# A change to a kernel

A Trainium2 kernel in raw Bass. Each change is traced through the code before it is run; then its result is given, and at the end why.

## The inputs

From the reference program:

~~~python
kernel_name = 'mk_decoder_preln_d1_seqx_r8_de60f3'
~~~

The reference program's inputs, by name, type and shape:

~~~text
x: float32 [8, 128, 256]
ctx_512: float32 [8, 128, 64]
L0_attn_Wq: float32 [256, 2048]
L0_attn_Wk: float32 [256, 2048]
L0_attn_Wv: float32 [256, 2048]
L0_attn_Wo: float32 [2048, 256]
L0_attn_betas: float32 [1, 16, 1, 128]
L0_xattn_Wq: float32 [256, 256]
L0_xattn_Wkv_expand: float32 [512, 64]
L0_xattn_Wout: float32 [256, 256]
L0_ffn_gate_kernel: float32 [256, 8]
L0_ffn_w0_kernel: float32 [8, 256, 512]
L0_ffn_w1_kernel: float32 [8, 256, 512]
L0_ffn_wo_kernel: float32 [8, 512, 256]
~~~

## The kernel

This version passes the check below. Parts that the changes do not touch are left out, as marked.

~~~python
from contextlib import ExitStack
import concourse.bass as bass
from concourse import mybir
F32 = mybir.dt.float32
F32R = mybir.dt.float32r
BF16 = mybir.dt.bfloat16
I32 = mybir.dt.int32
U32 = mybir.dt.uint32
ALU = mybir.AluOpType
ACT = mybir.ActivationFunctionType
AX = mybir.AxisListType
P = 128
BANK = 512
B, S, D = 8, 128, 256
KD = D // P
H, DK, SEG = 16, 128, 64
HB = 4
HALVES = B // HB
TOK = HB * S
GH = 4
NG = H // GH
NH, NGRP = HALVES * H, HALVES * NG
LN_EPS = 1e-5
MASKED = -3.0e38
ATT_SCALE = 1.0 / float(DK) ** 0.5
class Core:
    def __init__(self, nc, ctx):
        self.nc, self.ctx = nc, ctx
        self.psum = ctx.enter_context(nc.psum_tensor("psum", [P, 8 * BANK], F32))
        self.bank = [self.psum[:, i * BANK:(i + 1) * BANK] for i in range(8)]
# ... lines 31 to 34 left out
    def sb(self, name, shape, dt, ctx=None):
        return (ctx or self.ctx).enter_context(self.nc.sbuf_tensor(name, shape, dt))
    def sem(self, name):
        return self.ctx.enter_context(self.nc.semaphore(name))
def wait_past(eng, sem, value):
    if not isinstance(value, int) or value > 0:
        eng.wait_ge(sem, value)
class Head:
    def __init__(self, half, first, loop=None):
        turns = loop if loop is not None else 0
        self.half, self.j, self.looped = half, first % GH, loop is not None
        self.h = turns * GH + first
        self.n = turns * GH + (first + half * H)
        self.pair = turns * (GH // 2) + (first + half * H) // 2
        self.group = turns + (first + half * H) // GH
    def at(self, half, h):
        return not self.looped and self.half == half and self.h == h
def head_steps(eng, step):
    for half in range(HALVES):
        step(Head(half, 0))
        with eng.Fori(0, NG - 1) as turn:
            for first in range(1, 1 + GH):
                step(Head(half, first, turn))
        for h in range(H - 3, H):
            step(Head(half, h))
def attention_phase(c, x, betas, wqk, wv, wo, beta_dram):
    nc = c.nc
    phase = ExitStack()
    def sb(name, shape, dt):
        return c.sb(name, shape, dt, phase)
# ... lines 65 to 69 left out
    xt_hi = sb("a_xt_hi", [P, KD, B * S], F32R)
    xt_lo = sb("a_xt_lo", [P, KD, B * S], F32R)
    qk_raw = sb("a_qk_raw", [P, 2, 2 * KD * DK], F32)
    qk_hi = sb("a_qk_hi", [P, 2, 2 * KD * DK], F32R)
    qk_lo = sb("a_qk_lo", [P, 2, 2 * KD * DK], F32R)
    wo_sb = sb("a_wo", [P, H, D], F32)
    wv_raw = sb("a_wv_raw", [P, KD, GH * DK], F32)
    wv_hi = sb("a_wv_hi", [P, KD, GH * DK], F32R)
    wv_lo = sb("a_wv_lo", [P, KD, GH * DK], F32R)
    gate_in = sb("a_gate_in", [H, DK], F32)
    gate_exp = sb("a_gate_exp", [H, 2, DK], F32)
    gate = sb("a_gate", [H, 2, DK], F32)
    gate_x = sb("a_gate_x", [P, H * DK], F32)
    gate_y = sb("a_gate_y", [P, H * DK], F32)
    v_x = sb("a_v_x", [P, HB, GH * DK], F32)
    v_y = sb("a_v_y", [P, HB, GH * DK], F32)
    qk = sb("a_qk", [P, 2 * TOK + SEG], F32)
    relu_neg = sb("a_relu_neg", [P, 2, HB, SEG], F32)
    exp_neg = sb("a_exp_neg", [P, 2, HB, SEG], F32)
# ... lines 89 to 95 left out
    weights_t = sb("a_weights_t", [P, HB, S], F32)
    att = sb("a_att", [P, H, HB * 2, H, SEG // H], F32)
# ... lines 98 to 103 left out
    lin_ps = c.bank[3][:, 0:HB * (SEG + 1)].rearrange("p (b t) -> p b t", b=HB)
    t_ps = c.bank[4][:, :].rearrange("p (b s) -> p b s", b=HB)
    att_ps = c.bank[5][:, :].rearrange("p (b s) -> p b s", b=HB)
    o_ps = [c.bank[6], c.bank[7]]
    sem = c.sem
    x_loaded = [sem(f"x_loaded{i}") for i in range(HALVES)]
    gate_loaded, gate_exped, gate_made, gate_stored = (sem(f"gate_{s}") for s in ("loaded", "exped", "made", "stored"))
# ... lines 111 to 113 left out
    xt_done, xt_hi_ready, xt_lo_ready = sem("xt_done"), sem("xt_hi_ready"), sem("xt_lo_ready")
    qk_loaded = [sem(f"qk_loaded{i}") for i in range(2)]
    wo_loaded = sem("wo_loaded")
    wv_loaded = sem("wv_loaded")
    qk_hi_ready, qk_lo_ready = sem("qk_hi_ready"), sem("qk_lo_ready")
    wv_hi_ready, wv_lo_ready = sem("wv_hi_ready"), sem("wv_lo_ready")
    proj_done, qk_ready = sem("proj_done"), sem("qk_ready")
# ... lines 121 to 125 left out
    att_done, att_ready = sem("att_done"), sem("att_ready")
    v_done, v_ready = sem("v_done"), sem("v_ready")
    out_done, x_added = sem("out_done"), sem("x_added")
    with nc.Block() as block:
        @block.sync
        def _(sp):
            xv = x.rearrange("b s d -> s b d")
            def load_qk(h, slot):
                sp.dma_start(qk_raw[:, slot, :], wqk[bass.ds(h, 1)].rearrange("a p n -> (a p) n")).then_inc(qk_loaded[slot], 16)
            def load_wv(g):
                sp.dma_start(wv_raw[:, :, :], wv[bass.ds(g, 1)].rearrange("a p (k n) -> (a p) k n", k=KD)).then_inc(wv_loaded, 16)
            sp.dma_start(c.x_sb[:, 0:HB, :], xv[:, 0:HB, :]).then_inc(x_loaded[0], 16)
            sp.dma_start(c.x_sb[:, HB:B, :], xv[:, HB:B, :]).then_inc(x_loaded[1], 16)
            load_qk(0, 0)
            load_wv(0)
            load_qk(1, 1)
            sp.dma_start(wo_sb[:, :, :], wo.rearrange("h v n -> v h n")).then_inc(wo_loaded, 16)
            def step(s):
                if s.half < HALVES - 1 or s.looped or s.h < H - 2:
                    ahead = s.h + 2 if s.looped else (s.h + 2) % H
                    sp.wait_ge(qk_lo_ready, s.n + 1)
                    load_qk(ahead, s.j % 2)
                if s.j == 1 and not s.at(HALVES - 1, H - 3):
                    sp.wait_ge(wv_lo_ready, s.group + 1)
                    load_wv(s.group - s.half * NG + 1 if s.looped else (s.group + 1) % NG)
            head_steps(sp, step)
        @block.gpsimd
        def _(pool):
# ... lines 154 to 171 left out
            beta_rows = beta_dram.rearrange("a h v -> a (h v)")
            pool.dma_start(gate_x[0:SEG, :], beta_rows[0:1, :].to_broadcast([SEG, H * DK])).then_inc(gate_spread, 16)
            pool.dma_start(gate_x[SEG:P, :], beta_rows[1:2, :].to_broadcast([SEG, H * DK])).then_inc(gate_spread, 16)
            pool.dma_start(gate_y[:, :], beta_rows[1:2, :].to_broadcast([P, H * DK])).then_inc(gate_spread, 16)
            def split_qk(n, slot):
                pool.wait_ge(qk_hi_ready, n + 1)
                pool.tensor_tensor(qk_lo[:, slot, :], qk_raw[:, slot, :], qk_hi[:, slot, :], ALU.subtract).then_inc(qk_lo_ready, 1)
            def split_wv(group):
                pool.wait_ge(wv_hi_ready, group + 1)
                pool.tensor_tensor(wv_lo[:, :, :], wv_raw[:, :, :], wv_hi[:, :, :], ALU.subtract).then_inc(wv_lo_ready, 1)
            split_qk(0, 0)
            split_wv(0)
            split_qk(1, 1)
            def step(s):
                if s.half < HALVES - 1 or s.looped or s.h < H - 2:
                    split_qk(s.n + 2, s.j % 2)
                if s.j == 2 and not s.at(HALVES - 1, H - 2):
                    split_wv(s.group + 1)
            head_steps(pool, step)
        @block.scalar
        def _(act):
            act.wait_ge(gate_loaded, 16)
            act.activation(gate_exp[:, 0, :], gate_in[:, :], ACT.Exp, scale=-1.0).then_inc(gate_exped, 1)
            act.activation(gate_exp[:, 1, :], gate_in[:, :], ACT.Exp).then_inc(gate_exped, 1)
            act.wait_ge(var_ready, 1)
            act.wait_ge(consts_ready, 1)
            act.activation(std[:, :], meanvar[:, :, 1], ACT.Sqrt, bias=c.eps[:, :]).then_inc(std_ready, 1)
            def split_qk(n, pair, slot):
                act.wait_ge(qk_loaded[slot], pair * 16 + 16)
                act.activation(qk_hi[:, slot, :], qk_raw[:, slot, :], ACT.Copy).then_inc(qk_hi_ready, 1)
            def split_wv(group):
                act.wait_ge(wv_loaded, group * 16 + 16)
                act.activation(wv_hi[:, :, :], wv_raw[:, :, :], ACT.Copy).then_inc(wv_hi_ready, 1)
            def evacuate_qk(n):
                act.wait_ge(proj_done, n * 2 + 1)
                act.activation(qk[:, 0:TOK], q_ps[:, :], ACT.Copy).then_inc(qk_ready, 1)
                act.wait_ge(proj_done, n * 2 + 2)
                act.activation(qk[:, TOK + SEG:2 * TOK + SEG], k_ps[:, :], ACT.Copy).then_inc(qk_ready, 1)
                act.wait_ge(qk_ready, n * 2 + 2)
                act.activation(relu_neg[:, :, :, :], linear_in, ACT.Relu, scale=-1.0).then_inc(relu_ready, 1)
                act.wait_ge(relu_ready, n + 1)
                act.activation(exp_neg[:, :, :, :], relu_neg[:, :, :, :], ACT.Exp, scale=-1.0).then_inc(expneg_ready, 1)
            def transposed_x(half):
                for k in range(KD):
                    act.wait_ge(xt_done, half * KD + k + 1)
                    act.activation(xt_hi[:, k, half * TOK:(half + 1) * TOK], c.bank[4 + k][:, :], ACT.Copy).then_inc(xt_hi_ready, 1)
            split_qk(0, 0, 0)
            split_wv(0)
            transposed_x(0)
            split_qk(1, 0, 1)
            evacuate_qk(0)
            transposed_x(1)
            def step(s):
                act.wait_ge(shifted_ready, s.n + 1)
                act.activation(probs[:, :, :], shifted[:, :, :], ACT.Exp, scale=ATT_SCALE).then_inc(probs_ready, 1)
                if s.half < HALVES - 1 or s.looped or s.h < H - 2:
                    split_qk(s.n + 2, s.pair + 1, s.j % 2)
                if not s.at(HALVES - 1, H - 1):
                    evacuate_qk(s.n + 1)
                act.wait_ge(att_done, s.n + 1)
                if s.at(1, 0):
                    act.wait_ge(out_done, HB)
                act.activation(att[:, :, :, bass.ds(s.h, 1), :].rearrange("p c g h q -> p (h g) q c"),
                               att_ps.rearrange("p b (g q c) -> p (b g) q c", g=2, c=H), ACT.Copy).then_inc(att_ready, 1)
                if s.j == 2 and not s.at(HALVES - 1, H - 2):
                    act.wait_ge(v_done, s.group * HB + HB)
                    split_wv(s.group + 1)
            head_steps(act, step)
        @block.vector
        def _(dve):
            dve.memset(sigma[:, :, :, :], 1.0 / DK).then_inc(fills_ready, 1)
            dve.memset(sums[:, :, :], 1.0).then_inc(fills_ready, 1)
            dve.memset(weights[:, :, :, :], 0.0).then_inc(fills_ready, 1)
            dve.wait_ge(gate_exped, 2)
            dve.tensor_scalar(gate_exp[:, :, :], gate_exp[:, :, :], 1.0, None, ALU.add).then_inc(gate_made, 1)
            dve.wait_ge(gate_made, 1)
            dve.reciprocal(gate[:, :, :], gate_exp[:, :, :]).then_inc(gate_made, 1)
# ... lines 249 to 259 left out
            def normalise(half):
                for b in range(half * HB, (half + 1) * HB):
                    dve.tensor_scalar(xn[:, b, :], c.x_sb[:, b, :], meanvar[:, b, 0:1], rstd[:, b:b + 1],
                                      ALU.subtract, ALU.mult).then_inc(xn_ready, 1)
            def transposed_x(half):
                for k in range(KD):
                    dve.wait_ge(xt_hi_ready, half * KD + k + 1)
                    hi = xt_hi[:, k, half * TOK:(half + 1) * TOK]
                    dve.tensor_tensor(xt_lo[:, k, half * TOK:(half + 1) * TOK], c.bank[4 + k][:, :], hi,
                                      ALU.subtract).then_inc(xt_lo_ready, 1)
            def sigma_of(n):
                dve.wait_ge(expneg_ready, n + 1)
                dve.scalar_tensor_tensor(out=sigma[:, :, :, 0:SEG], in0=linear_in, scalar=1.0, in1=exp_neg[:, :, :, :],
                                         op0=ALU.add, op1=ALU.max).then_inc(sigma_ready, 1)
            def scaled_values(group, cols):
                for b in range(HB):
                    v_ps = c.bank[b % 2]
                    dve.wait_ge(v_done, group * HB + b + 1)
                    dve.tensor_tensor(v_x[:, b, :], v_ps[:, :], gate_x[:, cols], ALU.mult)
                    dve.tensor_tensor(v_y[:, b, :], v_ps[:, :], gate_y[:, cols], ALU.mult).then_inc(v_ready, 1)
            normalise(0)
            normalise(1)
            transposed_x(0)
            sigma_of(0)
            dve.wait_ge(gate_spread, 48)
            scaled_values(0, bass.ds(0, GH * DK))
            transposed_x(1)
            def step(s):
                dve.wait_ge(soft_done, s.n + 1)
                dve.tensor_reduce(row_max[:, :], soft_ps, AX.X, ALU.max).then_inc(max_ready, 1)
                dve.wait_ge(max_ready, s.n + 1)
                dve.tensor_tensor(shifted[:, :, :], soft_ps, row_max[:, :].unsqueeze(2).to_broadcast([P, HB, SEG]),
                                  ALU.subtract).then_inc(shifted_ready, 1)
                dve.wait_ge(lin_done, s.n + 1)
                dve.tensor_reduce(sums[SEG:P, 1, :], lin_ps[SEG:P, :, :], AX.X, ALU.add)
                dve.wait_ge(probs_ready, s.n + 1)
                dve.tensor_reduce(sums[:, 0, :], probs[:, :, :], AX.X, ALU.add).then_inc(sums_ready, 1)
                dve.wait_ge(sums_ready, s.n + 1)
                dve.reciprocal(inv[:, :, :], sums[:, :, :]).then_inc(inv_ready, 1)
                dve.wait_ge(inv_ready, s.n + 1)
                if not s.at(0, 0):
                    dve.wait_ge(t_done, s.n)
                for seg in range(2):
                    rows = slice(seg * SEG, (seg + 1) * SEG)
                    dve.tensor_tensor(weights[rows, :, seg, :], probs[rows, :, :],
                                      inv[rows, 0, :].unsqueeze(2).to_broadcast([SEG, HB, SEG]), ALU.mult)
                dve.tensor_tensor(weights[SEG:P, :, 0, :], lin_ps[SEG:P, :, 0:SEG],
                                  inv[SEG:P, 1, :].unsqueeze(2).to_broadcast([SEG, HB, SEG]), ALU.mult).then_inc(weights_ready, 1)
                if s.at(1, 0):
                    add_output(0)
                dve.wait_ge(t_done, s.n + 1)
                dve.tensor_copy(weights_t[:, :, :], t_ps).then_inc(wt_ready, 1)
                if not s.at(HALVES - 1, H - 1):
                    sigma_of(s.n + 1)
                if s.j == GH - 1 and not s.at(HALVES - 1, H - 1):
                    first = s.group - s.half * NG + 1 if s.looped else (s.group + 1) % NG
                    scaled_values(s.group + 1, bass.ds(first * (GH * DK), GH * DK))
            def add_output(half):
                for b in range(HB):
                    dve.wait_ge(out_done, half * HB + b + 1)
                    rows = c.x_sb[:, half * HB + b, :]
                    dve.tensor_tensor(rows, rows, o_ps[b % 2][:, 0:D], ALU.add).then_inc(x_added, 1)
            head_steps(dve, step)
            add_output(HALVES - 1)
        @block.tensor
        def _(pe):
            def transpose_x(half):
                for k in range(KD):
                    pe.wait_ge(xn_ready, (half + 1) * HB)
                    for b in range(HB):
                        last = pe.transpose(c.bank[4 + k][:, b * S:(b + 1) * S],
                                            xn[:, half * HB + b, k * P:(k + 1) * P], c.ident[:, :])
                    last.then_inc(xt_done, 1)
            def split_product(out, left, right, pick_l, pick_r, start=True):
                n = 0
                for k in range(KD):
                    for a, b in ((0, 0), (0, 1), (1, 0)):
                        last = pe.matmul(out, pick_l(left[a], k), pick_r(right[b], k),
                                         start=start and n == 0, stop=n == 3 * KD - 1, skip_group_check=not start)
                        n += 1
                return last
            def project(n, half, slot, free):
                pe.wait_ge(qk_lo_ready, n + 1)
                toks = slice(half * TOK, (half + 1) * TOK)
                for i, out in enumerate((q_ps, k_ps)):
                    if free:
                        pe.wait_ge(qk_ready, n * 2 + i - 1)
                    split_product(out[:, :], (qk_hi, qk_lo), (xt_hi, xt_lo),
                                  lambda w, k: w[:, slot, (i * KD + k) * DK:(i * KD + k + 1) * DK],
                                  lambda t, k: t[:, k, toks]).then_inc(proj_done, 1)
            def project_values(n, half, group):
                pe.wait_ge(wv_lo_ready, group + 1)
                pe.wait_ge(qk_ready, n * 2 + 2)
                for b in range(HB):
                    if b >= 2:
                        pe.wait_ge(v_ready, group * HB + b - 1)
                    at = (half * HB + b) * S
                    split_product(c.bank[b % 2][:, :], (xt_hi, xt_lo), (wv_hi, wv_lo),
                                  lambda t, k: t[:, k, at:at + S], lambda w, k: w[:, k, :]).then_inc(v_done, 1)
            def soft_scores(n):
                pe.wait_ge(qk_ready, n * 2 + 2)
                pe.matmul(c.bank[2][:, 0:HB * SEG], c.ident_b[:, :], mask[:, :, :], start=True, stop=False,
                          skip_group_check=True)
                for b in range(HB):
                    for seg in range(2):
                        at = slice(seg * SEG, (seg + 1) * SEG)
                        last = pe.matmul(soft_ps[at, b, :], q_sb[:, b, at], k_sb[:, b, at], start=False, stop=True,
                                         skip_group_check=True)
                last.then_inc(soft_done, 1)
            def linear_scores(n):
                pe.wait_ge(sigma_ready, n + 1)
                for b in range(HB):
                    last = pe.matmul(lin_ps[SEG:P, b, :], sigma[:, 0, b, 0:SEG], sigma[:, 1, b, :], start=True, stop=True)
                last.then_inc(lin_done, 1)
            def output(half):
                pe.wait_ge(wo_loaded, 16)
                pe.wait_ge(att_ready, (half + 1) * H)
                for b in range(HB):
                    if half * HB + b >= 2:
                        pe.wait_ge(x_added, half * HB + b - 1)
                    for i in range(H):
                        last = pe.matmul(o_ps[b % 2][:, 0:D], att[:, i, 2 * b:2 * b + 2, :, :].rearrange("p g h q -> p (g h q)"),
                                         wo_sb[:, i, :], start=i == 0, stop=i == H - 1)
                    last.then_inc(out_done, 1)
            pe.wait_ge(consts_ready, 5)
            pe.wait_ge(fills_ready, 3)
            transpose_x(0)
            pe.wait_ge(xt_lo_ready, KD)
            project(0, 0, 0, False)
            project_values(0, 0, 0)
            soft_scores(0)
            linear_scores(0)
            transpose_x(1)
            def step(s):
                if s.j == 0:
                    pe.wait_ge(v_ready, s.group * HB + HB)
                if not s.at(HALVES - 1, H - 1):
                    next_half = s.half + 1 if s.at(s.half, H - 1) else s.half
                    if s.at(0, H - 1):
                        pe.wait_ge(xt_lo_ready, HALVES * KD)
                    project(s.n + 1, next_half, (s.j + 1) % 2, True)
                pe.wait_ge(weights_ready, s.n + 1)
                for b in range(HB):
                    last = pe.transpose(t_ps[:, b, :], weights[:, b, :, :].rearrange("p g t -> p (g t)"), c.ident[:, :])
                last.then_inc(t_done, 1)
                if not s.at(HALVES - 1, H - 1):
                    soft_scores(s.n + 1)
                pe.wait_ge(wt_ready, s.n + 1)
                if not s.at(0, 0):
                    pe.wait_ge(att_ready, s.n)
                cols = slice(s.j * DK, (s.j + 1) * DK)
                for b in range(HB):
                    pe.matmul(att_ps[:, b, 0:SEG], v_y[:, b, cols], weights_t[:, b, 0:SEG], start=True, stop=True)
                    last = pe.matmul(att_ps[:, b, SEG:S], v_x[:, b, cols], weights_t[:, b, SEG:S], start=True, stop=True)
                last.then_inc(att_done, 1)
                if not s.at(HALVES - 1, H - 1):
                    linear_scores(s.n + 1)
                    if s.j == GH - 1:
                        project_values(s.n + 1, next_half, s.group + 1)
                if s.at(s.half, H - 1):
                    output(s.half)
            head_steps(pe, step)
    phase.close()
NX, HD, L = 16, 16, 64
CROSS_SCALE = 1.0 / float(HD) ** 0.5
CH = NX // 2
ROWG = 32
def cross_phase(c, ctx_t, wq_t, wkv_t, wout_t):
    nc = c.nc
    phase = ExitStack()
    def sb(name, shape, dt):
        return c.sb(name, shape, dt, phase)
# ... lines 432 to 458 left out
    o_ps = c.bank[6][:, 0:NX * (HD + 1)].rearrange("p (h d) -> p h d", h=NX)
    ht_ps = c.bank[7][:, 0:KD * S]
    y_ps = c.bank[7][:, KD * S:KD * S + D]
    sem = c.sem
# ... lines 463 to 471 left out
    def chunk_heads(ch):
        return [(r * 4 + k * 2 + odd, 2 * ch + r, k, odd) for r in range(2) for k in range(KD) for odd in range(2)]
    def batches(eng, step):
        step(0, 0)
        step(1, 1)
# ... lines 477 to 481 left out
        def _(sp):
            sp.dma_start(ctx_in[:, :, :], ctx_t.rearrange("b l s -> l b s")).then_inc(w_loaded, 16)
            sp.dma_start(wkv[:, :], wkv_t).then_inc(w_loaded, 16)
            sp.dma_start(wq[:, :, :], wq_t.rearrange("(k p) n -> p k n", p=P)).then_inc(w_loaded, 16)
            sp.dma_start(wout[:, :, :], wout_t.rearrange("(k p) n -> p k n", p=P)).then_inc(w_loaded, 16)
            c.load_experts(sp, zero_rows)
        @block.gpsimd
        def _(pool):
            pool.memset(zero_rows[:, :], 0.0).then_inc(c.zeros_made, 1)
            pool.wait_ge(c.zeros_made, 1)
            pool.memset(mask[:, :, :], 0.0).then_inc(consts, 1)
            pool.memset(v_aug[:, :, :, HD:HD + 1], 1.0).then_inc(consts, 1)
            pool.memset(parity[:, :], 0.0).then_inc(consts, 1)
            pool.wait_ge(consts, 3)
            pool.affine_select(out=mask[:, :, :], in_=mask[:, :, :], compare_op=ALU.is_ge, fill=MASKED, base=0,
                               pattern=[[0, 4], [-1, S]], channel_multiplier=1).then_inc(consts, 1)
            n = 4
            for odd in range(2):
                col = parity[:, odd:odd + 1]
                for start in range(HD * odd, P, 2 * HD):
                    for base, fill in ((start, 1.0), (start + HD, 0.0)):
                        if base < P:
                            pool.wait_ge(consts, n)
                            pool.affine_select(out=col, in_=col, compare_op=ALU.is_gt, fill=fill, base=base,
                                               pattern=[[0, 1]], channel_multiplier=-1).then_inc(consts, 1)
                            n += 1
            c.n_x_consts = n
            pool.wait_ge(consts, n)
        @block.scalar
        def _(act):
            for i in range(4):
                act.wait_ge(kv_done, i + 1)
                act.activation(k_t[:, i // 2, (i % 2) * BANK:(i % 2 + 1) * BANK], c.bank[i][:, :], ACT.Copy).then_inc(kv_ready, 1)
            for i in range(4):
                act.wait_ge(kv_done, 5 + i)
                act.activation(v_aug[:, 2 * i:2 * i + 2, :, 0:HD], c.bank[4 + i][:, :].rearrange("p (b h d) -> p b h d", b=2, h=NX),
                               ACT.Copy).then_inc(kv_ready, 1)
            act.wait_ge(var_ready, 1)
            act.activation(std[:, :], meanvar[:, :, 1], ACT.Sqrt, bias=c.eps[:, :]).then_inc(std_ready, 1)
            for i in range(4):
                act.wait_ge(q_done, i + 1)
                act.activation(q_t[:, i // 2, (i % 2) * BANK:(i % 2 + 1) * BANK], c.bank[4 + i][:, :], ACT.Copy).then_inc(q_ready, 1)
            def step(b, static):
                for ch in range(2):
                    u = 2 * b + ch
                    act.wait_ge(shifted_ready, u + 1)
                    if not static == 0:
                        act.wait_ge(t_done, u - 1)
                    act.activation(probs[:, ch, :, :], shifted[:, :, :], ACT.Exp, scale=CROSS_SCALE).then_inc(probs_ready, 1)
                    act.wait_ge(t_done, u + 1)
                    if not static == 0:
                        act.wait_ge(pv_done, u - 1)
                    act.activation(probs_t[:, ch, :, :], t_ps, ACT.Copy).then_inc(t_ready, 1)
                    if ch == 0 and static != 0:
                        head_columns(b - 1)
            def head_columns(b):
                act.wait_ge(ht_done, b + 1)
                act.activation(heads_t[:, :, :], ht_ps.rearrange("p (k s) -> p k s", k=KD), ACT.Copy).then_inc(ht_ready, 1)
            batches(act, step)
            head_columns(B - 1)
# ... lines 542 to 569 left out
            def step(b, static):
                for ch in range(2):
                    u = 2 * b + ch
                    dve.wait_ge(s_done, u + 1)
                    dve.tensor_reduce(row_max[:, ch, :], s_ps[ch], AX.X, ALU.max).then_inc(max_ready, 1)
                    dve.wait_ge(max_ready, u + 1)
                    if not (static == 0 and ch == 0):
                        dve.wait_ge(probs_ready, u)
                    dve.tensor_tensor(shifted[:, :, :], s_ps[ch], row_max[:, ch, :].unsqueeze(2).to_broadcast([P, CH, S]),
                                      ALU.subtract).then_inc(shifted_ready, 1)
                    if static != B - 1:
                        select(b + 1, ch)
                    if ch == 0 and static != 0:
                        normalise(b - 1)
                    if ch == 1 and static != 0:
                        add_output(b - 1)
            def normalise(b):
                dve.wait_ge(pv_done, 2 * b + 2)
                dve.reciprocal(inv[:, :], o_ps[:, :, HD]).then_inc(inv_ready, 1)
                dve.wait_ge(inv_ready, b + 1)
                dve.tensor_tensor(heads[:, :, :], o_ps[:, :, 0:HD], inv[:, :].unsqueeze(2).to_broadcast([P, NX, HD]),
                                  ALU.mult).then_inc(heads_ready, 1)
            def add_output(b):
                dve.wait_ge(y_done, b + 1)
                rows = c.x_sb[:, bass.ds(b, 1), :].rearrange("p b d -> p (b d)")
                dve.tensor_tensor(rows, rows, y_ps, ALU.add).then_inc(y_added, 1)
# ... lines 596 to 660 left out
            def project(b):
                pe.wait_ge(ht_ready, b + 1)
                for k in range(KD):
                    last = pe.matmul(y_ps, heads_t[:, k, :], wout[:, k, :], start=k == 0, stop=k == KD - 1)
                last.then_inc(y_done, 1)
            scores(0, 0, True)
            def step(b, static):
                scores(b, 1, static == 0)
                if static != 0:
                    weigh(b - 1, 1)
                transpose_weights(b, 0, static == 0)
                if static != 0:
                    transpose_heads(b - 1)
                if static != B - 1:
                    scores(b + 1, 0, False)
                if static != 0:
                    project(b - 1)
                weigh(b, 0)
                transpose_weights(b, 1, False)
# ... lines 680 to 684 left out
NE, M = 8, 512
KM = M // P
TOPK = 2
TILES = (TOPK * B * S + NE * (P - 1)) // P
EW = 2 * KD * M + KM * D
def expert_phase(c, gate_w, rows_dram, out_dram, out):
    nc = c.nc
    phase = ExitStack()
    def sb(name, shape, dt):
        return c.sb(name, shape, dt, phase)
# ... lines 695 to 704 left out
    before = sb("e_before", [P, P], BF16)
# ... lines 706 to 741 left out
    sem = c.sem
# ... lines 743 to 756 left out
        for slot in range(2):
# ... lines 758 to 763 left out
    def more(left, n):
        return left is None or left >= n
    with nc.Block() as block:
        @block.sync
        def _(sp):
            sp.dma_start(gate[:, :, :], gate_w.rearrange("(k p) e -> p k e", p=P)).then_inc(gate_loaded, 16)
            sp.wait_ge(scattered, 16 * TOPK * B)
            def load(tile, slot):
                sp.dma_start(x_rows[:, slot, :], rows_dram[bass.ds(tile * P, P), :]).then_inc(x_loaded[slot], 16)
            load(0, 0)
            load(1, 1)
            sp.wait_ge(x_done, 1)
            load(2, 0)
            def step(tile, slot, pair, left):
                if more(left, 3):
                    sp.wait_ge(x_done, tile + 2)
                    load(tile + 3, 1 - slot)
                sp.wait_ge(y_ready, tile + 1)
                sp.dma_start(out_dram[bass.ds(tile * P, P), :], y_rows[:, slot, :]).then_inc(y_stored[slot], 16)
            tiles(sp, step)
            for b in range(B):
                sp.wait_ge(mixed, TOPK * (b + 1))
                sp.dma_start(out[b], c.x_sb[:, b, :]).then_inc(out_stored, 16)
            sp.wait_ge(out_stored, 16 * B)
        @block.gpsimd
        def _(pool):
            pool.memset(ones[:, :], 1.0).then_inc(consts, 1)
            pool.memset(before[:, :], 1.0).then_inc(consts, 1)
            pool.wait_ge(consts, 2)
            pool.affine_select(out=before[:, :], in_=before[:, :], compare_op=ALU.is_gt, fill=0.0, base=0,
                               pattern=[[1, P]], channel_multiplier=-1).then_inc(consts, 1)
            pool.wait_ge(consts, 3)
            pool.iota(iota_i[:, :], pattern=[[1, 32]], base=0, channel_multiplier=0).then_inc(iota_made, 1)
            pool.wait_ge(iota_made, 1)
            pool.wait_ge(rows_known, 1)
            pool.wait_ge(c.rows_cleared, 16)
            for b in range(B):
                for k in range(TOPK):
                    pool.indirect_dma_start(out=rows_dram, out_offset=bass.IndirectOffsetOnAxis(ap=row[:, k, b:b + 1], axis=0),
                                            in_=xn[:, b, :], in_offset=None).then_inc(scattered, 16)
            for slot in range(2):
                pool.wait_ge(y_stored[slot], 16 * ((TILES + 1 - slot) // 2))
            for b in range(B):
                for k in range(TOPK):
                    pool.indirect_dma_start(out=picked[:, k, b, :], out_offset=None, in_=out_dram,
                                            in_offset=bass.IndirectOffsetOnAxis(ap=row[:, k, b:b + 1], axis=0)).then_inc(gathered[b], 16)
        @block.scalar
        def _(act):
            act.wait_ge(var_ready, 1)
            act.activation(std[:, :], meanvar[:, :, 1], ACT.Sqrt, bias=c.eps[:, :]).then_inc(std_ready, 1)
            act.wait_ge(diff_ready, 1)
            act.activation(ratio[:, :], diff[:, :], ACT.Exp).then_inc(ratio_ready, 1)
            def columns(tile, slot):
                act.wait_ge(x_done, tile + 1)
                act.activation(x_cols[:, slot, :, :], x_ps, ACT.Copy).then_inc(x_ready, 1)
            def silu_of(tile, slot):
                act.wait_ge(h_done, tile * 2 + 1)
                act.activation(silu[:, slot, :], h_ps[slot][0], ACT.Silu).then_inc(silu_ready, 1)
            columns(0, 0)
            columns(1, 1)
            silu_of(0, 0)
            def step(tile, slot, pair, left):
                act.wait_ge(t_done, tile + 1)
                act.activation(inner_t[:, slot, :, :], t_ps, ACT.Copy).then_inc(t_ready, 1)
                if more(left, 2):
                    columns(tile + 2, slot)
                if more(left, 1):
                    silu_of(tile + 1, 1 - slot)
            tiles(act, step)
# ... lines 833 to 903 left out
            def step(tile, slot, pair, left):
                if more(left, 1):
                    gated(tile + 1, 1 - slot)
                dve.wait_ge(y_done, tile + 1)
                wait_past(dve, y_stored[slot], pair * 16)
                dve.tensor_copy(y_rows[:, slot, :], y_ps[slot]).then_inc(y_ready, 1)
# ... lines 910 to 918 left out
        def _(pe):
# ... lines 920 to 970 left out
            columns(1, 1, 0, False)
            def step(tile, slot, pair, left):
                if more(left, 1):
                    at_next = expert_of(tile + 1)
                    expand(tile + 1, 1 - slot, 0, at_next)
                transpose_inner(tile, slot)
                if more(left, 2):
                    columns(tile + 2, slot, pair + 1, False)
                if more(left, 1):
                    expand(tile + 1, 1 - slot, 1, at_next)
                reduce(tile, slot, pair, expert_of(tile))
            tiles(pe, step)
    phase.close()
def decoder_layer(nc, x, betas, wqk, wv, wo, ctx_t, xwq_t, xwkv_t, xwout_t, gate_w, expert_w, out):
    gates_dram = nc.dram_tensor("gates_dram", (2, H, DK), F32, kind="Internal").ap()
    rows_dram = nc.dram_tensor("rows_dram", (TILES * P, D), F32, kind="Internal").ap()
    out_dram = nc.dram_tensor("expert_out_dram", (TILES * P, D), F32, kind="Internal").ap()
    with ExitStack() as ctx:
# ... lines 989 to 992 left out
        def load_experts(sp, zero_rows):
            sp.wait_ge(c.zeros_made, 1)
            sp.dma_start(rows_dram.rearrange("(n p) d -> p n d", p=P), zero_rows[:, :].unsqueeze(1).to_broadcast([P, TILES, D])).then_inc(c.rows_cleared, 16)
            for e in range(NE):
                sp.dma_start(c.expert_w[:, e * EW:(e + 1) * EW], expert_w[e]).then_inc(c.experts_loaded, 16)
# ... lines 998 to 1000 left out
def kernel(x, ctx_512, L0_attn_Wq, L0_attn_Wk, L0_attn_Wv, L0_attn_Wo, L0_attn_betas, L0_xattn_Wq, L0_xattn_Wkv_expand,
# ... lines 1002 to 1004 left out
    from concourse.bass_utils import run_bass_kernel_spmd
    def laid(a):
        return np.ascontiguousarray(a)
    def rows(w):
        w = np.asarray(w)
        lead = w.shape[:-2]
        w = w.reshape(*lead, w.shape[-2] // P, P, w.shape[-1])
        return np.moveaxis(w, -3, -2).reshape(*lead, P, -1)
    def by_head(w, n):
        w = np.asarray(w)
        return np.moveaxis(w.reshape(w.shape[0], H // n, n * DK), 1, 0)
    arrays = {
        "x": laid(x),
        "betas": laid(L0_attn_betas),
        "wqk": laid(np.concatenate([rows(by_head(L0_attn_Wq, 1)), rows(by_head(L0_attn_Wk, 1))], axis=-1)),
        "wv": laid(rows(by_head(L0_attn_Wv, GH))),
        "wo": laid(np.asarray(L0_attn_Wo).reshape(H, DK, D)),
        "ctx_t": laid(np.asarray(ctx_512).transpose(0, 2, 1)),
        "xwq_t": laid(np.asarray(L0_xattn_Wq).T),
# ... lines 1024 to 1029 left out
    args = [nc.dram_tensor(f"in_{name}", a.shape, mybir.dt.from_np(a.dtype), kind="ExternalInput").ap() for name, a in arrays.items()]
    out = nc.dram_tensor("out_0", (B, S, D), F32, kind="ExternalOutput").ap()
# ... lines 1032 to 1035 left out
~~~

## The check

Each version is built for the chip and then run in the instruction-level simulator with its race detector on. The run must end, and the outputs must be finite and agree with the reference within bounds. A version can fail by a data race, a semaphore race, a deadlock, NaN or inf, wrong values, a read of memory that it has not written, or a refusal by the build. The simulator fills memory that was never written with NaN and refuses most reads of bytes that still belong to an earlier tile. The race detector takes semaphore waits and drains, with what follows from them, as order. Queue order serves between TensorE's matmuls and transposes, except in the row-tile case below; on another engine it does not order a compute instruction's write after an earlier compute instruction's read, whatever the distance. It also counts as data races, when nothing orders them, two engines on one PSUM bank and 32-partition quadrant, reads included; two matmuls from different row tiles of one tiling mode into one bank and quadrant; and two Pool instructions in which different Q7 cores both read or both write the same 16 partitions, the cores being counted from each operand's start partition. A wait on an engine's compute instruction covers its earlier compute instructions. Most reads of SBUF or PSUM bytes last written under another tensor's name are refused, padding included.

## Change 1, to the kernel above

~~~diff
--- before.py
+++ after.py
@@ -17,9 +17,9 @@
 HB = 4
 HALVES = B // HB
 TOK = HB * S
-GH = 4
+TURN = 4
+GH = 2
 NG = H // GH
-NH, NGRP = HALVES * H, HALVES * NG
 LN_EPS = 1e-5
 MASKED = -3.0e38
 ATT_SCALE = 1.0 / float(DK) ** 0.5
@@ -42,18 +42,24 @@
 class Head:
     def __init__(self, half, first, loop=None):
         turns = loop if loop is not None else 0
-        self.half, self.j, self.looped = half, first % GH, loop is not None
-        self.h = turns * GH + first
-        self.n = turns * GH + (first + half * H)
-        self.pair = turns * (GH // 2) + (first + half * H) // 2
-        self.group = turns + (first + half * H) // GH
+        self.half, self.j, self.looped = half, first % TURN, loop is not None
+        self.member, self.slot = self.j % GH, self.j // GH
+        self.h = turns * TURN + first
+        self.n = turns * TURN + (first + half * H)
+        self.pair = turns * (TURN // GH) + (first + half * H) // GH
+        self.quad = turns + (first + half * H) // TURN
     def at(self, half, h):
         return not self.looped and self.half == half and self.h == h
+    def follows(self, n):
+        return self.looped or self.half < HALVES - 1 or self.h + n < H
+    def next_pair(self, n):
+        at = self.pair - self.half * NG + n
+        return at if self.looped else at % NG
 def head_steps(eng, step):
     for half in range(HALVES):
         step(Head(half, 0))
-        with eng.Fori(0, NG - 1) as turn:
-            for first in range(1, 1 + GH):
+        with eng.Fori(0, H // TURN - 1) as turn:
+            for first in range(1, 1 + TURN):
                 step(Head(half, first, turn))
         for h in range(H - 3, H):
             step(Head(half, h))
@@ -73,16 +79,16 @@
     qk_hi = sb("a_qk_hi", [P, 2, 2 * KD * DK], F32R)
     qk_lo = sb("a_qk_lo", [P, 2, 2 * KD * DK], F32R)
     wo_sb = sb("a_wo", [P, H, D], F32)
-    wv_raw = sb("a_wv_raw", [P, KD, GH * DK], F32)
-    wv_hi = sb("a_wv_hi", [P, KD, GH * DK], F32R)
-    wv_lo = sb("a_wv_lo", [P, KD, GH * DK], F32R)
+    wv_raw = sb("a_wv_raw", [P, 2, KD, GH * DK], F32)
+    wv_hi = sb("a_wv_hi", [P, 2, KD, GH * DK], F32R)
+    wv_lo = sb("a_wv_lo", [P, 2, KD, GH * DK], F32R)
     gate_in = sb("a_gate_in", [H, DK], F32)
     gate_exp = sb("a_gate_exp", [H, 2, DK], F32)
     gate = sb("a_gate", [H, 2, DK], F32)
     gate_x = sb("a_gate_x", [P, H * DK], F32)
     gate_y = sb("a_gate_y", [P, H * DK], F32)
-    v_x = sb("a_v_x", [P, HB, GH * DK], F32)
-    v_y = sb("a_v_y", [P, HB, GH * DK], F32)
+    v_x = sb("a_v_x", [P, 2, HB, GH * DK], F32)
+    v_y = sb("a_v_y", [P, 2, HB, GH * DK], F32)
     qk = sb("a_qk", [P, 2 * TOK + SEG], F32)
     relu_neg = sb("a_relu_neg", [P, 2, HB, SEG], F32)
     exp_neg = sb("a_exp_neg", [P, 2, HB, SEG], F32)
@@ -104,7 +110,8 @@
     lin_ps = c.bank[3][:, 0:HB * (SEG + 1)].rearrange("p (b t) -> p b t", b=HB)
     t_ps = c.bank[4][:, :].rearrange("p (b s) -> p b s", b=HB)
     att_ps = c.bank[5][:, :].rearrange("p (b s) -> p b s", b=HB)
-    o_ps = [c.bank[6], c.bank[7]]
+    v_ps = c.bank[6].rearrange("p (b n) -> p b n", b=2)
+    o_ps = [c.bank[7][:, i * D:(i + 1) * D] for i in range(2)]
     sem = c.sem
     x_loaded = [sem(f"x_loaded{i}") for i in range(HALVES)]
     gate_loaded, gate_exped, gate_made, gate_stored = (sem(f"gate_{s}") for s in ("loaded", "exped", "made", "stored"))
@@ -114,7 +121,7 @@
     xt_done, xt_hi_ready, xt_lo_ready = sem("xt_done"), sem("xt_hi_ready"), sem("xt_lo_ready")
     qk_loaded = [sem(f"qk_loaded{i}") for i in range(2)]
     wo_loaded = sem("wo_loaded")
-    wv_loaded = sem("wv_loaded")
+    wv_loaded = [sem(f"wv_loaded{i}") for i in range(2)]
     qk_hi_ready, qk_lo_ready = sem("qk_hi_ready"), sem("qk_lo_ready")
     wv_hi_ready, wv_lo_ready = sem("wv_hi_ready"), sem("wv_lo_ready")
     proj_done, qk_ready = sem("proj_done"), sem("qk_ready")
@@ -132,22 +139,23 @@
             xv = x.rearrange("b s d -> s b d")
             def load_qk(h, slot):
                 sp.dma_start(qk_raw[:, slot, :], wqk[bass.ds(h, 1)].rearrange("a p n -> (a p) n")).then_inc(qk_loaded[slot], 16)
-            def load_wv(g):
-                sp.dma_start(wv_raw[:, :, :], wv[bass.ds(g, 1)].rearrange("a p (k n) -> (a p) k n", k=KD)).then_inc(wv_loaded, 16)
+            def load_wv(g, slot):
+                sp.dma_start(wv_raw[:, slot, :, :], wv[bass.ds(g, 1)].rearrange("a p (k n) -> (a p) k n", k=KD)).then_inc(wv_loaded[slot], 16)
             sp.dma_start(c.x_sb[:, 0:HB, :], xv[:, 0:HB, :]).then_inc(x_loaded[0], 16)
             sp.dma_start(c.x_sb[:, HB:B, :], xv[:, HB:B, :]).then_inc(x_loaded[1], 16)
             load_qk(0, 0)
-            load_wv(0)
+            load_wv(0, 0)
             load_qk(1, 1)
+            load_wv(1, 1)
             sp.dma_start(wo_sb[:, :, :], wo.rearrange("h v n -> v h n")).then_inc(wo_loaded, 16)
             def step(s):
-                if s.half < HALVES - 1 or s.looped or s.h < H - 2:
+                if s.follows(2):
                     ahead = s.h + 2 if s.looped else (s.h + 2) % H
                     sp.wait_ge(qk_lo_ready, s.n + 1)
                     load_qk(ahead, s.j % 2)
-                if s.j == 1 and not s.at(HALVES - 1, H - 3):
-                    sp.wait_ge(wv_lo_ready, s.group + 1)
-                    load_wv(s.group - s.half * NG + 1 if s.looped else (s.group + 1) % NG)
+                if s.member == 0 and s.follows(4):
+                    sp.wait_ge(wv_lo_ready, s.pair + 1)
+                    load_wv(s.next_pair(2), s.slot)
             head_steps(sp, step)
         @block.gpsimd
         def _(pool):
@@ -176,17 +184,19 @@
             def split_qk(n, slot):
                 pool.wait_ge(qk_hi_ready, n + 1)
                 pool.tensor_tensor(qk_lo[:, slot, :], qk_raw[:, slot, :], qk_hi[:, slot, :], ALU.subtract).then_inc(qk_lo_ready, 1)
-            def split_wv(group):
+            def split_wv(group, slot):
                 pool.wait_ge(wv_hi_ready, group + 1)
-                pool.tensor_tensor(wv_lo[:, :, :], wv_raw[:, :, :], wv_hi[:, :, :], ALU.subtract).then_inc(wv_lo_ready, 1)
+                pool.tensor_tensor(wv_lo[:, slot, :, :], wv_raw[:, slot, :, :], wv_hi[:, slot, :, :],
+                                   ALU.subtract).then_inc(wv_lo_ready, 1)
             split_qk(0, 0)
-            split_wv(0)
+            split_wv(0, 0)
             split_qk(1, 1)
+            split_wv(1, 1)
             def step(s):
-                if s.half < HALVES - 1 or s.looped or s.h < H - 2:
-                    split_qk(s.n + 2, s.j % 2)
-                if s.j == 2 and not s.at(HALVES - 1, H - 2):
-                    split_wv(s.group + 1)
+                if s.follows(2):
+                    split_qk(s.n + 2, s.member)
+                if s.member == 1 and s.follows(3):
+                    split_wv(s.pair + 2, s.slot)
             head_steps(pool, step)
         @block.scalar
         def _(act):
@@ -199,9 +209,9 @@
             def split_qk(n, pair, slot):
                 act.wait_ge(qk_loaded[slot], pair * 16 + 16)
                 act.activation(qk_hi[:, slot, :], qk_raw[:, slot, :], ACT.Copy).then_inc(qk_hi_ready, 1)
-            def split_wv(group):
-                act.wait_ge(wv_loaded, group * 16 + 16)
-                act.activation(wv_hi[:, :, :], wv_raw[:, :, :], ACT.Copy).then_inc(wv_hi_ready, 1)
+            def split_wv(turn_pair, slot):
+                act.wait_ge(wv_loaded[slot], turn_pair * 16 + 16)
+                act.activation(wv_hi[:, slot, :, :], wv_raw[:, slot, :, :], ACT.Copy).then_inc(wv_hi_ready, 1)
             def evacuate_qk(n):
                 act.wait_ge(proj_done, n * 2 + 1)
                 act.activation(qk[:, 0:TOK], q_ps[:, :], ACT.Copy).then_inc(qk_ready, 1)
@@ -216,16 +226,17 @@
                     act.wait_ge(xt_done, half * KD + k + 1)
                     act.activation(xt_hi[:, k, half * TOK:(half + 1) * TOK], c.bank[4 + k][:, :], ACT.Copy).then_inc(xt_hi_ready, 1)
             split_qk(0, 0, 0)
-            split_wv(0)
+            split_wv(0, 0)
             transposed_x(0)
             split_qk(1, 0, 1)
+            split_wv(0, 1)
             evacuate_qk(0)
             transposed_x(1)
             def step(s):
                 act.wait_ge(shifted_ready, s.n + 1)
                 act.activation(probs[:, :, :], shifted[:, :, :], ACT.Exp, scale=ATT_SCALE).then_inc(probs_ready, 1)
-                if s.half < HALVES - 1 or s.looped or s.h < H - 2:
-                    split_qk(s.n + 2, s.pair + 1, s.j % 2)
+                if s.follows(2):
+                    split_qk(s.n + 2, s.pair + 1, s.member)
                 if not s.at(HALVES - 1, H - 1):
                     evacuate_qk(s.n + 1)
                 act.wait_ge(att_done, s.n + 1)
@@ -233,9 +244,9 @@
                     act.wait_ge(out_done, HB)
                 act.activation(att[:, :, :, bass.ds(s.h, 1), :].rearrange("p c g h q -> p (h g) q c"),
                                att_ps.rearrange("p b (g q c) -> p (b g) q c", g=2, c=H), ACT.Copy).then_inc(att_ready, 1)
-                if s.j == 2 and not s.at(HALVES - 1, H - 2):
-                    act.wait_ge(v_done, s.group * HB + HB)
-                    split_wv(s.group + 1)
+                if s.member == 1 and s.follows(3):
+                    act.wait_ge(v_done, s.n + 1)
+                    split_wv(s.quad + 1, s.slot)
             head_steps(act, step)
         @block.vector
         def _(dve):
@@ -271,18 +282,19 @@
                 dve.wait_ge(expneg_ready, n + 1)
                 dve.scalar_tensor_tensor(out=sigma[:, :, :, 0:SEG], in0=linear_in, scalar=1.0, in1=exp_neg[:, :, :, :],
                                          op0=ALU.add, op1=ALU.max).then_inc(sigma_ready, 1)
-            def scaled_values(group, cols):
-                for b in range(HB):
-                    v_ps = c.bank[b % 2]
-                    dve.wait_ge(v_done, group * HB + b + 1)
-                    dve.tensor_tensor(v_x[:, b, :], v_ps[:, :], gate_x[:, cols], ALU.mult)
-                    dve.tensor_tensor(v_y[:, b, :], v_ps[:, :], gate_y[:, cols], ALU.mult).then_inc(v_ready, 1)
+            def scaled_values(v, gates, group, part, slot):
+                cols = gates[:, bass.ds(group * (GH * DK), GH * DK)]
+                return dve.tensor_tensor(v[:, slot, 2 * part:2 * part + 2, :], v_ps,
+                                         cols.unsqueeze(1).to_broadcast([P, 2, GH * DK]), ALU.mult)
             normalise(0)
             normalise(1)
             transposed_x(0)
             sigma_of(0)
             dve.wait_ge(gate_spread, 48)
-            scaled_values(0, bass.ds(0, GH * DK))
+            for part in range(2):
+                dve.wait_ge(v_done, part + 1)
+                scaled_values(v_x, gate_x, 0, part, 0)
+                scaled_values(v_y, gate_y, 0, part, 0).then_inc(v_ready, 1)
             transposed_x(1)
             def step(s):
                 dve.wait_ge(soft_done, s.n + 1)
@@ -307,18 +319,22 @@
                                   inv[SEG:P, 1, :].unsqueeze(2).to_broadcast([SEG, HB, SEG]), ALU.mult).then_inc(weights_ready, 1)
                 if s.at(1, 0):
                     add_output(0)
+                if s.follows(2):
+                    if not s.at(0, 0):
+                        dve.wait_ge(att_done, s.n)
+                    dve.wait_ge(v_done, s.n + 3)
+                    scaled_values(v_x, gate_x, s.next_pair(1), s.member, 1 - s.slot)
                 dve.wait_ge(t_done, s.n + 1)
                 dve.tensor_copy(weights_t[:, :, :], t_ps).then_inc(wt_ready, 1)
                 if not s.at(HALVES - 1, H - 1):
                     sigma_of(s.n + 1)
-                if s.j == GH - 1 and not s.at(HALVES - 1, H - 1):
-                    first = s.group - s.half * NG + 1 if s.looped else (s.group + 1) % NG
-                    scaled_values(s.group + 1, bass.ds(first * (GH * DK), GH * DK))
+                if s.follows(2):
+                    scaled_values(v_y, gate_y, s.next_pair(1), s.member, 1 - s.slot).then_inc(v_ready, 1)
             def add_output(half):
                 for b in range(HB):
                     dve.wait_ge(out_done, half * HB + b + 1)
                     rows = c.x_sb[:, half * HB + b, :]
-                    dve.tensor_tensor(rows, rows, o_ps[b % 2][:, 0:D], ALU.add).then_inc(x_added, 1)
+                    dve.tensor_tensor(rows, rows, o_ps[b % 2], ALU.add).then_inc(x_added, 1)
             head_steps(dve, step)
             add_output(HALVES - 1)
         @block.tensor
@@ -347,15 +363,15 @@
                     split_product(out[:, :], (qk_hi, qk_lo), (xt_hi, xt_lo),
                                   lambda w, k: w[:, slot, (i * KD + k) * DK:(i * KD + k + 1) * DK],
                                   lambda t, k: t[:, k, toks]).then_inc(proj_done, 1)
-            def project_values(n, half, group):
+            def project_values(fill, half, group, part, slot):
                 pe.wait_ge(wv_lo_ready, group + 1)
-                pe.wait_ge(qk_ready, n * 2 + 2)
-                for b in range(HB):
-                    if b >= 2:
-                        pe.wait_ge(v_ready, group * HB + b - 1)
-                    at = (half * HB + b) * S
-                    split_product(c.bank[b % 2][:, :], (xt_hi, xt_lo), (wv_hi, wv_lo),
-                                  lambda t, k: t[:, k, at:at + S], lambda w, k: w[:, k, :]).then_inc(v_done, 1)
+                if not (isinstance(fill, int) and fill == 0):
+                    pe.wait_ge(v_ready, fill)
+                for i in range(2):
+                    at = (half * HB + 2 * part + i) * S
+                    last = split_product(v_ps[:, i, :], (xt_hi, xt_lo), (wv_hi, wv_lo),
+                                         lambda t, k: t[:, k, at:at + S], lambda w, k: w[:, slot, k, :])
+                last.then_inc(v_done, 1)
             def soft_scores(n):
                 pe.wait_ge(qk_ready, n * 2 + 2)
                 pe.matmul(c.bank[2][:, 0:HB * SEG], c.ident_b[:, :], mask[:, :, :], start=True, stop=False,
@@ -378,7 +394,7 @@
                     if half * HB + b >= 2:
                         pe.wait_ge(x_added, half * HB + b - 1)
                     for i in range(H):
-                        last = pe.matmul(o_ps[b % 2][:, 0:D], att[:, i, 2 * b:2 * b + 2, :, :].rearrange("p g h q -> p (g h q)"),
+                        last = pe.matmul(o_ps[b % 2], att[:, i, 2 * b:2 * b + 2, :, :].rearrange("p g h q -> p (g h q)"),
                                          wo_sb[:, i, :], start=i == 0, stop=i == H - 1)
                     last.then_inc(out_done, 1)
             pe.wait_ge(consts_ready, 5)
@@ -386,18 +402,20 @@
             transpose_x(0)
             pe.wait_ge(xt_lo_ready, KD)
             project(0, 0, 0, False)
-            project_values(0, 0, 0)
+            for part in range(2):
+                project_values(part, 0, 0, part, 0)
             soft_scores(0)
             linear_scores(0)
             transpose_x(1)
             def step(s):
-                if s.j == 0:
-                    pe.wait_ge(v_ready, s.group * HB + HB)
                 if not s.at(HALVES - 1, H - 1):
                     next_half = s.half + 1 if s.at(s.half, H - 1) else s.half
-                    if s.at(0, H - 1):
+                    project(s.n + 1, next_half, 1 - s.member, True)
+                if s.follows(2):
+                    if s.at(0, H - 2):
                         pe.wait_ge(xt_lo_ready, HALVES * KD)
-                    project(s.n + 1, next_half, (s.j + 1) % 2, True)
+                    project_values(s.n + 2, s.half + 1 if s.at(0, H - 2) or s.at(0, H - 1) else s.half,
+                                   s.pair + 1, s.member, 1 - s.slot)
                 pe.wait_ge(weights_ready, s.n + 1)
                 for b in range(HB):
                     last = pe.transpose(t_ps[:, b, :], weights[:, b, :, :].rearrange("p g t -> p (g t)"), c.ident[:, :])
@@ -407,15 +425,15 @@
                 pe.wait_ge(wt_ready, s.n + 1)
                 if not s.at(0, 0):
                     pe.wait_ge(att_ready, s.n)
-                cols = slice(s.j * DK, (s.j + 1) * DK)
+                if s.at(HALVES - 1, H - 2) or s.at(0, 0):
+                    pe.wait_ge(v_ready, s.n + 2)
+                cols = slice(s.member * DK, (s.member + 1) * DK)
                 for b in range(HB):
-                    pe.matmul(att_ps[:, b, 0:SEG], v_y[:, b, cols], weights_t[:, b, 0:SEG], start=True, stop=True)
-                    last = pe.matmul(att_ps[:, b, SEG:S], v_x[:, b, cols], weights_t[:, b, SEG:S], start=True, stop=True)
+                    pe.matmul(att_ps[:, b, 0:SEG], v_y[:, s.slot, b, cols], weights_t[:, b, 0:SEG], start=True, stop=True)
+                    last = pe.matmul(att_ps[:, b, SEG:S], v_x[:, s.slot, b, cols], weights_t[:, b, SEG:S], start=True, stop=True)
                 last.then_inc(att_done, 1)
                 if not s.at(HALVES - 1, H - 1):
                     linear_scores(s.n + 1)
-                    if s.j == GH - 1:
-                        project_values(s.n + 1, next_half, s.group + 1)
                 if s.at(s.half, H - 1):
                     output(s.half)
             head_steps(pe, step)
@@ -1017,7 +1035,7 @@
         "x": laid(x),
         "betas": laid(L0_attn_betas),
         "wqk": laid(np.concatenate([rows(by_head(L0_attn_Wq, 1)), rows(by_head(L0_attn_Wk, 1))], axis=-1)),
-        "wv": laid(rows(by_head(L0_attn_Wv, GH))),
+        "wv": laid(rows(by_head(L0_attn_Wv, GH)[[*range(NG), 0]])),
         "wo": laid(np.asarray(L0_attn_Wo).reshape(H, DK, D)),
         "ctx_t": laid(np.asarray(ctx_512).transpose(0, 2, 1)),
         "xwq_t": laid(np.asarray(L0_xattn_Wq).T),
~~~

### Trace

1. Hunks in order.
 - Constants: `TURN = 4`, `GH = 2`, so NG = 8; `NH, NGRP` removed.
 - `Head`: `member`, `slot`, `pair`, `quad`, `follows`, `next_pair`; loop bound `H // TURN - 1`.
 - `wv_raw/hi/lo`, `v_x`, `v_y`: second slot dimension, half the columns.
 - PSUM: `v_ps` takes bank 6; both `o_ps` move into bank 7.
 - `wv_loaded` becomes two semaphores.
 - SP, Pool, ACT: `load_wv`, `split_wv` per pair and slot.
 - DVE: `scaled_values` takes one part per step, v_x before `t_done`, v_y after.
 - `add_output` and `output` use `o_ps[b % 2]` whole.
 - PE: `project_values` per part each step; the attention matmul gains a slot index.
 - Host: `wv` gains a ninth row that repeats group 0.

2. Does the head arithmetic hold? `Fori(0, 3)` with first 1..4 covers h = 1..12, then 13, 14, 15. At turn 1, first 3, half 0: h = 7, j = 3, member 1, slot 1, pair 2 + 1 = 3, quad 1 + 0 = 1. At turn 2, first 4: h = 12, j = 0, slot 0, pair 4 + 2 = 6, quad 2 + 1 = 3. Thus pair is n // 2, slot is pair % 2 and quad is pair // 2 throughout.

3. Do wv loads, splits and semaphore counts agree? The prologue loads pairs 0 and 1. Step n = 2p loads pair p + 2 after `sp.wait_ge(wv_lo_ready, s.pair + 1)`, which is the Pool split of pair p, and that split itself followed ACT's split. The ACT wait for pair p + 2 is `(quad + 1) * 16 + 16`: for p = 0 on slot 0 that is 32, the second load of that slot. For p = 13 (half 1, h = 11), quad is 6, slot 1, so the wait is 128, the eighth load. The counts agree.
 Bounds: `s.next_pair(2)` at half 0, h = 12, looped, is 8, and `[*range(NG), 0]` gives nine rows, row 8 being group 0, the right one for half 1.
 At half 1, h = 12 the step is looped, so `follows(4)` is true and a load of row 8 into slot 0 is issued as a seventeenth pair. `split_wv` at h = 13 is not looped, and 13 + 3 < 16 is false. That last load is consumed by nobody, and no printed wait names it before `phase.close()`. Whether later buffers lie on those bytes depends on lines left out, so it stays only a possible fault.

4. Can a weight slot be overwritten while the PE still reads it? Fill f covers pair f // 2, part f % 2. ACT at n = 2p + 1 does `act.wait_ge(v_done, s.n + 1)`, that is 2p + 2, so both fills of pair p are finished before `wv_hi` of that slot is rewritten. Pool follows `wv_hi_ready`, so `wv_lo` inherits the order.

5. Do v_done and v_ready match? The PE prologue makes fills 0 and 1, step n makes fill n + 2 (n = 0..29), total 32. The PE waits `v_ready` >= n + 2 before rewriting bank 6, meaning fills 0..n + 1 are drained by DVE. DVE waits `v_done` >= n + 3, then reads; its increment rides on the v_y product, so both reads precede the next PE write. At n = 30 the explicit wait of 32 equals the total. Within a fill the second product's start clears written bits of bank 6 only after the first product is finished; the Trainium skill's PSUM page says that clears bits and not data, so the first half survives.

6. v_x and v_y reuse: step n writes slot `1 - s.slot`, last read by pair p - 1. `dve.wait_ge(att_done, s.n)` covers heads through n - 1, so for n = 2p the last reader 2p - 1 is done. The reading PE waits at n = 2p for `v_ready` 2p + 2 inside `project_values`, which is both parts of pair p. Columns `member * 128` fit 256. Ordered.

7. Is there a cycle? DVE step n waits `v_done` n + 3, issued by the PE before its transposes of step n; the PE needs `v_ready` n + 2 from the end of DVE step n - 1, and `wv_lo_ready` pair + 2 from an ACT split at the end of step 2p - 1. That split needs `att_done` 2p, from PE step 2p - 1. All dependencies point backwards. The new half at h = 14 waits `xt_lo_ready` for 4, signalled by DVE's prologue. No cycle appears.

8. DVE operands: each `scaled_values` reads one PSUM tensor, v_ps of shape [128, 2, 256], and one broadcast SBUF gate of the same shape. Only one PSUM input, so that form is legal. `next_pair(1)` is at most 7 in loops and wraps to 0 at half 0, h = 14.

9. Output banks. Before, `o_ps = [c.bank[6], c.bank[7]]` put even and odd b in different banks. Now `o_ps = [c.bank[7][:, i * D:(i + 1) * D] for i in range(2)]`: D is 256 and BANK is 512, so columns 0..255 and 256..511 of the one bank 7, all four quadrants. Does any wait keep the PE off bank 7 while DVE reads it?
 In `output(0)`: b = 0 needs `wo_loaded` and `att_ready` 16, writes o_ps[0], and raises `out_done` to 1. For b = 1, `half * HB + b >= 2` is false, so the PE issues sixteen matmuls into o_ps[1] without waiting. DVE, at step (1, 0), runs `dve.wait_ge(out_done, half * HB + b + 1)`, 1 for b = 0, and reads `o_ps[0]`. Nothing orders that read against the b = 1 matmuls.
 For b = 2 the PE waits `x_added` >= 1, which covers only the read of b = 0; DVE's read of o_ps[1] for b = 1 starts at `out_done` 2 and is unordered with the b = 2 writes. In half 1, b = 0 waits `x_added` 3, yet DVE's fourth read was finished earlier: PE head steps after 16 wait on `weights_ready`, later in DVE's program than `add_output(0)`. The b = 1 and later pairs repeat the overlap.
 Disjoint columns do not help. The Trainium skill's PSUM page says a TensorE write and a VectorE read in one bank and quadrant collide even at disjoint columns. The old two-bank wait distance of two is therefore one too long for one bank. This is followed to a data race.

10. Weighing. Step 9 is an unordered PE write and DVE read on bank 7 in all quadrants, present on every schedule because no wait connects them; it is met around head 16. The unconsumed load of step 3 is only possible, and later. The rest of the new slots and counts close. The forecast is that the race detector will report a PSUM bank conflict between `output` and `add_output`.

Verdict before the run: it fails with a data race (chance of passing: 4 in 100).

### Result

The version failed with a data race.

~~~text
PsumBankConflict: PSUM bank conflict (core 0): DVE READ(psum) and the earlier PE WRITE(psum) both use PSUM bank 7, partitions 0-31, and nothing orders them: the earlier instruction is PE instruction #875 and engine DVE is only synchronized with PE instructions through #865.
Prior Instruction I-1971 :  PE Matmult out=[dt.float32@psum_set+3840:[[4096, 128], [1, 256]]] in=[dt.float32@a_wo_set+2304:[[4096, 128], [1, 256]], dt.float32@a_att_set+4736:[[8192, 128], [1, 128]]] start_tensor_calc=False stop_tensor_calc=False tile_size=(128, 128) tile_position=(0, 0) 
Current Instruction I-1109 : DVE TensorTensor wait:S[out_done]>=1 out=[dt.float32@x_sb_set:[[2048, 128], [1, 256]]] in=[dt.float32@x_sb_set:[[2048, 128], [1, 256]], dt.float32@psum_set+3584:[[4096, 128], [1, 256]]] op=AluOpType.add  update:S[x_added]++1
~~~

## Trying a fix

Step 9 found this: PE #875 writes `o_ps[1]` at 3840 while DVE, behind `out_done` >= 1, reads `o_ps[0]` at 3584, both bank 7. Each output must await the previous read. Step 3's unconsumed slot-0 load also needs a wait, at count 144, before `phase.close()`.

~~~diff
--- before.py
+++ after.py
@@ -158,4 +158,5 @@
                     load_wv(s.next_pair(2), s.slot)
             head_steps(sp, step)
+            sp.wait_ge(wv_loaded[0], (NG + 1) * 16)
         @block.gpsimd
         def _(pool):
@@ -392,6 +393,6 @@
                 pe.wait_ge(att_ready, (half + 1) * H)
                 for b in range(HB):
-                    if half * HB + b >= 2:
-                        pe.wait_ge(x_added, half * HB + b - 1)
+                    if half * HB + b >= 1:
+                        pe.wait_ge(x_added, half * HB + b)
                     for i in range(H):
                         last = pe.matmul(o_ps[b % 2], att[:, i, 2 * b:2 * b + 2, :, :].rearrange("p g h q -> p (g h q)"),
~~~

Every output but the first now follows the DVE read before it, so bank 7 has one user at a time. DVE reaches `add_output(0)` from scores issued before `output(0)`, so no cycle arises. Slot 0 takes nine loads, eight consumed and one spare, hence 144 is reached. What remains is a wrong count there or a fault in left-out lines, both small risks. Chance of passing: 87 in 100.

The patched version passed the check.

The run confirms both hunks together; neither was tested alone, and the patched version was not run on a chip. It cures the fault: every `output` group but the first follows DVE's previous read. It gives up the overlap of one group's matmuls with the previous addition. The statement above that the spare load "also needs a wait" is not proven: whether later buffers meet the spare load rests on left-out lines. The count holds: slot 0 takes nine loads, 9 × 16 = 144.

## Why change 1 failed

The rule is in the Trainium skill's PSUM page: a PE write and a VectorE read in one bank and quadrant collide even at disjoint columns, raising `PSUM_COLLISION` with wrong read data. Before the change the same waits were safe, because consecutive b lay in banks 6 and 7 and b waited for the read of b − 2. A chip run where the two accesses overlap in time would be harmed (not run).

The trace in hindsight. Step 9 decided it and predicted the reported pair. Recounted: 32 fills, `v_ready` 18 after head 15, seventeen wv loads, and 128 as the eighth load of slot 1 all hold.

The seventeenth load that step 3 found is still consumed by nobody; the patched version only has SP wait until it has landed. No message named that load, so its effect without the wait stays open. Later pairs, such as the b = 1 read against the b = 2 writes, are likely conflicts too in the failing version, but the message names only the first. The new wait of the second half's b = 0 group adds nothing there, since DVE's fourth read was already ordered before it, as step 9 found.

To carry over. When two ping-pong PSUM buffers are moved into one bank, recheck every wait whose distance assumed two banks: disjoint columns do not separate a TensorE write from a VectorE read in one bank and quadrant. When a buffer instead shares a bank with another use, check for waits in both directions.
